# A change to a kernel

A Trainium2 kernel in raw Bass. Each change is traced through the code before it is run; then its result is given, and at the end why.

## The inputs

The reference program's inputs, by name, type and shape:

~~~text
x: float32 [1, 512, 512]
ctx_1024: float32 [1, 8192, 512]
itok_BxS_0_4095: int32 [1, 512]
itok_BxS2_1_4095: int32 [1, 8192]
L0_xattn_W_q: float32 [512, 512]
L0_xattn_b_q: float32 [512]
L0_xattn_W_kv: float32 [512, 1024]
L0_xattn_b_kv: float32 [1024]
L0_xattn_W_o: float32 [512, 512]
L0_xattn_b_o: float32 [512]
L0_attn_w_qkv: float32 [512, 1536]
L0_attn_w_o: float32 [512, 512]
L0_attn_log_scale: float32 [16]
L0_ffn_router_w: float32 [32, 512]
L0_ffn_router_bias: float32 [32]
L0_ffn_gate_w: float32 [32, 128, 512]
L0_ffn_up_w: float32 [32, 128, 512]
L0_ffn_down_w: float32 [32, 512, 128]
L0_ffn_sgate_w: float32 [512, 512]
L0_ffn_sup_w: float32 [512, 512]
L0_ffn_sdown_w: float32 [512, 512]
~~~

## The kernel

This version passes the check below. Parts that the changes do not touch are left out, as marked.

~~~python
import math
from contextlib import ExitStack
import concourse.bass as bass
from concourse import mybir
F32 = mybir.dt.float32
F32R = mybir.dt.float32r
I32 = mybir.dt.int32
ALU = mybir.AluOpType
ACT = mybir.ActivationFunctionType
AX = mybir.AxisListType.X
T = 512
D = 512
NKEY = 8192
NCH = 16
NE = 36
SCALE = 1.0 / math.sqrt(32.0)
EPS = 1e-5
MAGIC = 12582912.0
INV2PI = 0.15915494309189535
P2A = 6.28125
P2B = 0.0019350051879882812
P2C = 3.019915981956753e-07
HALF_PI = 1.5707963267948966
NEG = -1.0e30
class Engine:
    def __init__(self, e, sem):
        self.e, self.sem, self.n, self.seen = e, sem, 0, {}
    def wait(self, *marks):
        for m in marks:
            if m is None:
                continue
            if isinstance(m, list):
                self.wait(*m)
                continue
            sem, value = m
            if self.seen.get(id(sem), 0) < value:
                self.e.wait_ge(sem, value)
                self.seen[id(sem)] = value
    def sig(self, ins):
        self.n += 1
        ins.then_inc(self.sem, 1)
        return (self.sem, self.n)
    def last(self):
        return (self.sem, self.n) if self.n else None
class Lane:
    def __init__(self, sem):
        self.sem, self.n = sem, 0
    def dma(self, q, out, in_):
        out, in_ = (a.bitcast(F32) if a.dtype == F32R else a for a in (out, in_))
        q.e.dma_start(out, in_).then_inc(self.sem, 16)
        self.n += 16
        return (self.sem, self.n)
def build(nc, A, out):
    top = ExitStack()
    with top:
        def sem(name):
            return top.enter_context(nc.semaphore(name))
        PE = Engine(nc.tensor, sem("pe_done"))
        DV = Engine(nc.vector, sem("dve_done"))
        AC = Engine(nc.scalar, sem("act_done"))
        PL = Engine(nc.gpsimd, sem("pool_done"))
        SP = Engine(nc.sync, sem("sp_done"))
        lanes = []
        def lane(name):
            lanes.append(Lane(sem(name)))
            return lanes[-1]
        def stack():
            st = ExitStack()
            def sb(name, shape, dt=F32):
                return st.enter_context(nc.sbuf_tensor(name, shape, dt))
            return st, sb
        def barrier(but=()):
            marks = [x.last() for x in (PE, DV, AC, PL)] + [(l.sem, l.n) for l in lanes if l.n and l not in but]
            for x in (PE, DV, AC, PL, SP):
                x.wait(marks)
        def split(src, hi, lo, ready, free=None, lo_engine=None):
            AC.wait(ready, free)
            m = AC.sig(nc.scalar.copy(hi, src))
            x = lo_engine or DV
            x.wait(ready, free, m)
            return x.sig(x.e.tensor_tensor(lo, src, hi.bitcast(F32), ALU.subtract))
        def mm3(o, lh, ll, rh, rl, nk, first=True, last=True, between=None):
            for k in range(nk):
                for i, (a_, b_) in enumerate(((lh, rh), (lh, rl), (ll, rh))):
                    ins = nc.tensor.matmul(o, a_(k), b_(k), start=first and k + i == 0,
                                           stop=last and k == nk - 1 and i == 2)
                    if between and k + i < nk + 1:
                        between()
            return ins
        kscr = nc.dram_tensor("kscr", (4, NCH, 2, 128, 512), F32, kind="Internal").ap()
        vscr = nc.dram_tensor("vscr", (4, NCH, 128, 512), F32, kind="Internal").ap()
        cscr = nc.dram_tensor("cscr", (8, 2, 2, 16, 2, 512), F32, kind="Internal").ap()
        qscr = nc.dram_tensor("qscr", (4, 128, 4, 512), F32, kind="Internal").ap()
        wscr = nc.dram_tensor("wscr", (NE, 512), F32, kind="Internal").ap()
        PS = top.enter_context(nc.psum_tensor("PS", [128, 8, 512], F32))
# ... lines 96 to 99 left out
        X = sbp("X", [128, 4, 512])
# ... lines 101 to 104 left out
        hpi = sbp("hpi", [128, 1])
        l_c = lane("l_const")
        l_a = lane("l_a")
        l_b = lane("l_b")
        l_w = lane("l_w")
        t_const = l_c.dma(SP, ident[:, :], A["c_ident"])
        t_const = l_c.dma(SP, cst[:, :], A["cst"])
# ... lines 112 to 115 left out
        def warm(n, bank):
            for i in range(n):
                nc.tensor.matmul(PS[:, bank, 0:128], ident[:, :], ident[:, :], start=True, stop=True)
        def normalize(src, xn, t, ready):
            DV.wait(ready)
            m = DV.sig(nc.vector.bn_stats(st6[:, t, :], src[:, t, :]))
            DV.wait(m)
            m = DV.sig(nc.vector.bn_aggr(mv[:, t, :], st6[:, t, :]))
            AC.wait(m, t_eps)
            m = AC.sig(nc.scalar.activation(rstd[:, t:t + 1], mv[:, t, 1:2], ACT.Sqrt, bias=epst[:, 0:1]))
            DV.wait(m)
            m = DV.sig(nc.vector.reciprocal(rstd[:, t:t + 1], rstd[:, t:t + 1]))
            DV.wait(m)
            return DV.sig(nc.vector.tensor_scalar(xn[:, t, :], src[:, t, :], mv[:, t, 0:1], rstd[:, t:t + 1],
                                                  ALU.subtract, ALU.mult))
        def transpose_tile(xn, hT, lT, t, ready):
            PE.wait(ready, t_const)
            for c in range(4):
                ins = nc.tensor.transpose(PS[:, 4 + t, c * 128:(c + 1) * 128], xn[:, t, c * 128:(c + 1) * 128], ident[:, :])
            cols = slice(t * 128, (t + 1) * 128)
            return split(PS[:, 4 + t, :].rearrange("p (c n) -> p c n", c=4), hT[:, :, cols], lT[:, :, cols], PE.sig(ins))
        def transpose_split(blk, hT, lT, ready, free=None):
            PE.wait(ready, t_const, free)
            tr = []
            for c in range(4):
                for t in range(4):
                    ins = nc.tensor.transpose(PS[:, c, t * 128:(t + 1) * 128], blk(t, c), ident[:, :])
                tr.append(PE.sig(ins))
            done = []
            for c in range(4):
                done.append(split(PS[:, c, :], hT[:, c, :], lT[:, c, :], tr[c], free))
            return done
        cross, sbc = stack()
        nm = sbc("nm", [128, 16, 4])
        R = [sbc(f"R{i}", [128, 4, 512], F32R) for i in range(4)]
# ... lines 151 to 153 left out
        Wl = sbt("Wl", [128, 4, 1024], F32R)
        khd = [sbt(f"khd{i}", [128, 4, 768], F32R) for i in range(2)]
        kh = [x_[:, :, 0:512] for x_ in khd]
        kl = sbt("kl", [128, 4, 512], F32R)
        qe = sbt("qe", [128, 4, 512])
        s1, sb1 = stack()
        mpart = sb1("mpart", [128, 16, 4, NCH])
        qh = sb1("qh", [128, 4, 512], F32R)
        ql = sb1("ql", [128, 4, 512], F32R)
        rel = [sb1(f"rel{i}", [128, 2, 2, 256]) for i in range(2)]
        l_q = lane("l_q")
        def write_parts(q, ln, parts, first=0):
            for i, p_ in enumerate(parts):
                m_ = ln.dma(q, qscr[first + i], p_[:, :, :])
            return m_
        def Qs(p_, ix, cols=slice(0, 512)):
            x_ = (Wh, Wl)[ix // 8]
            o_ = ix % 8 * 512
            return x_[p_, o_ // 1024, o_ % 1024 + cols.start:o_ % 1024 + cols.stop]
        s1b, sbx = stack()
        y = [sbx(f"y{i}", [128, 4, 512]) for i in range(1)]
        yh, yl = R[0:2], R[2:4]
        kr = [sbx(f"kr{i}", [128, 4, 512]) for i in range(2)]
        ks, vo = cs2[:, 0, :, :], [cs2[:, 1, :, :]]
        cs = [sbx(f"cs{i}", [128, 2, 512]) for i in range(2)]
        ang = sbx("ang", [128, 1536])
        nn = sbx("nn", [128, 1536])
        cosv = sbx("cosv", [128, 1536])
        sinv = sbx("sinv", [128, 1536])
        wq, wk, wv, xn, qsw = y[0], vo[0], kr[1], ks, ks
        xh, xl, wqh, wql = yh[1], yl[1], kh[1], kl
        posi = sinv[:, :].bitcast(I32)
        l_wv = lane("l_wv")
        wkv_ = A["wkv"].rearrange("(k p) n -> p k n", p=128)
        t_wq = l_w.dma(SP, wq[:, :, :], A["wq"].rearrange("(k p) n -> p k n", p=128))
# ... lines 189 to 192 left out
        tp = l_b.dma(AC, posi[:, 1024:1536], A["pos_q"].to_broadcast([128, 512]))
        t_wk = lane("l_wk").dma(SP, wk[:, :, :], wkv_[:, :, 0:512])
        t_wv = l_wv.dma(SP, wv[:, :, :], wkv_[:, :, 512:1024])
        AC.wait(t_wq)
        m = AC.sig(nc.scalar.copy(wqh[:, :, :], wq[:, :, :]))
        PL.wait(t_wq, m)
        t_wqs = PL.sig(nc.gpsimd.tensor_tensor(wql[:, :, :], wq[:, :, :], wqh[:, :, :].bitcast(F32), ALU.subtract))
        PE.wait(t_const)
        warm(22, 7)
        t_n = [normalize(X, xn, t, t_x) for t in range(4)]
        t_q = [transpose_tile(xn, xh, xl, t, t_n[t]) for t in range(4)]
        t_wks = split(wk[:, :, :], Wh[:, :, 0:512], Wl[:, :, 0:512], t_wk)
        t_wvs = split(wv[:, :, :], Wh[:, :, 512:1024], Wl[:, :, 512:1024], t_wv, None, PL)
        DV.wait(tp, t_const)
        m = DV.sig(nc.vector.tensor_copy(ang[:, :], posi))
        DV.wait(m)
        DV.sig(nc.vector.tensor_scalar(ang[:, 0:1024], ang[:, 0:1024], cst[:, 0:1], None, ALU.mult))
        m = DV.sig(nc.vector.tensor_scalar(ang[:, 1024:1536], ang[:, 1024:1536], cst[:, 3:4], None, ALU.mult))
        DV.wait(m)
        m = DV.sig(nc.vector.tensor_scalar(nn[:, :], ang[:, :], INV2PI, MAGIC, ALU.mult, ALU.add))
        DV.wait(m)
        m = DV.sig(nc.vector.tensor_scalar(nn[:, :], nn[:, :], MAGIC, None, ALU.subtract))
        for part in (P2A, P2B, P2C):
            DV.wait(m)
            m = DV.sig(nc.vector.scalar_tensor_tensor(ang[:, :], nn[:, :], -part, ang[:, :], ALU.mult, ALU.add))
        DV.wait(m)
        m = DV.sig(nc.vector.tensor_scalar(ang[:, :], ang[:, :], 3.1415925, -3.1415925, ALU.min, ALU.max))
        t_ang = m
        l_t = lane("l_table")
        l_y = lane("l_y")
        SP.wait(t_wqs)
        t_y0 = l_y.dma(SP, y[0][:, :, :], A["y"][0].rearrange("p (k n) -> p k n", k=4))
        t_y0s = split(y[0][:, :, :], yh[0][:, :, :], yl[0][:, :, :], t_y0, None, PL)
        PE.wait(t_q, t_wqs)
        ev = []
        for g in range(4):
# ... lines 229 to 231 left out
            AC.wait(t_qp)
            ev.append(AC.sig(nc.scalar.activation(qe[:, g, :], PS[:, 4 + g, :], ACT.Identity, bias=cst[:, 8 + g:9 + g])))
        def swap(q, ln, dst, src):
            for r in range(0, 128, 32):
                ln.dma(q, dst[r:r + 16, :, :], src[r + 16:r + 32, :, :])
                m_ = ln.dma(q, dst[r + 16:r + 32, :, :], src[r:r + 16, :, :])
            return m_
        AC.wait(t_ang)
        m = AC.sig(nc.scalar.activation(cosv[:, :], ang[:, :], ACT.Abs))
        AC.sig(nc.scalar.activation(sinv[:, :], ang[:, :], ACT.Sin))
        AC.wait(m, t_eps)
        t_cs = AC.sig(nc.scalar.activation(cosv[:, :], cosv[:, :], ACT.Sin, scale=-1.0, bias=hpi[:, 0:1]))
        DV.wait(t_cs)
        DV.sig(nc.vector.tensor_scalar(nn[:, 0:1024], sinv[:, 0:1024], -1.0, None, ALU.mult))
        t_sgn = DV.sig(nc.vector.tensor_scalar(nn[:, 1024:1536], sinv[:, 1024:1536], cst[:, 20:21], None, ALU.mult))
        SP.wait(t_y0s)
        t_y1 = l_y.dma(SP, y[0][:, :, :], A["y"][1].rearrange("p (k n) -> p k n", k=4))
        SP.wait(ev, t_q)
        t_sw = swap(SP, l_q, qsw, qe)
        SP.wait(t_cs, t_sgn)
        for s in range(2):
            for hf in range(2):
                for t, src in ((0, cosv), (1, nn if s == 0 else sinv)):
                    t_cscr = l_t.dma(SP, cscr[:, hf, s, :, t, :], src[:, hf * 512:(hf + 1) * 512])
        cosq, sinq = cosv[:, 1024:1536], nn[:, 1024:1536]
        DV.wait(ev, t_cs, t_sgn, t_sw)
        for g in range(4):
            a = DV.sig(nc.vector.tensor_tensor(qe[:, g, :], qe[:, g, :], cosq, ALU.mult))
            b = DV.sig(nc.vector.tensor_tensor(qsw[:, g, :], qsw[:, g, :], sinq, ALU.mult))
            DV.wait(a, b)
            t_qrot = DV.sig(nc.vector.tensor_tensor(qe[:, g, :], qe[:, g, :], qsw[:, g, :], ALU.add))
        def query_parts():
            t_qs = split(qe[:, :, :], qh[:, :, :], ql[:, :, :], t_qrot)
            SP.wait(t_qs)
            return t_qs, write_parts(SP, l_q, (qh, ql))
        l_cs = [lane(f"l_cs{i}") for i in range(2)]
        l_sw = lane("l_sw")
        l_ko = lane("l_ko")
        l_vo = lane("l_vo")
        yin, yhm, ylm, csm = {}, {}, {}, {}
        k_use, kh_out, kl_out, v_out, khm, khd_m, kl_m = {}, {}, {}, {}, {}, {}, {}
        kev, ropes, ropes_done = {}, {}, {}
        maxfree, cycle, half = [None] * 3, [0], {}
        bank = [0, ev[2:4]]
        k_use[-1] = t_qp
        slot, events = [0], {}
        def at_slot(n, fn, *a_):
            events.setdefault(n, []).append((fn, a_))
        def tick():
            for fn, a_ in events.pop(slot[0], []):
                fn(*a_)
            slot[0] += 1
        def load_y(c):
            if c < NCH:
                SP.wait(yhm.get(c - 1), ylm.get(c - 1))
                yin[c] = l_y.dma(SP, y[0][:, :, :], A["y"][c].rearrange("p (k n) -> p k n", k=4))
        def load_cs(c):
            if c < NCH:
                SP.wait(ropes_done.get(c - 2))
                for r in range(0, 128, 32):
                    csm[c] = l_cs[c % 2].dma(SP, cs[c % 2][r:r + 32, :, :],
                                             cscr[c // 2, c % 2].rearrange("s f t n -> (s f) t n"))
        def y_high(c, k):
            AC.wait(yin[c], k_use.get(c - 2))
            yhm[c] = AC.sig(nc.scalar.copy(yh[c % 2][:, k, :], y[0][:, k, :]))
        def y_low(c):
            PL.wait(yin[c], k_use.get(c - 2), yhm[c])
            ylm[c] = PL.sig(nc.gpsimd.tensor_tensor(yl[c % 2][:, :, :], y[0][:, :, :], yh[c % 2][:, :, :].bitcast(F32),
                                                    ALU.subtract))
            load_y(c + 1)
        def rope(c):
            SP.wait(kev[c], t_qrot, ropes_done.get(c - 1))
            t_sw = swap(SP, l_sw, ks, kr[c % 2])
            PL.wait(kev[c], csm[c])
            cosb = cs[c % 2][:, 0, :]
            sinb = cs[c % 2][:, 1, :]
            PL.wait(t_sw)
            ropes[c] = []
            for g in range(4):
                a = PL.sig(nc.gpsimd.tensor_tensor(kr[c % 2][:, g, :], kr[c % 2][:, g, :], cosb, ALU.mult))
                b_ = PL.sig(nc.gpsimd.tensor_tensor(ks[:, g, :], ks[:, g, :], sinb, ALU.mult))
                PL.wait(a, b_)
                ropes[c].append(PL.sig(nc.gpsimd.tensor_tensor(kr[c % 2][:, g, :], kr[c % 2][:, g, :], ks[:, g, :], ALU.add)))
            ropes_done[c] = ropes[c][3]
            load_cs(c + 2)
        def key_high(c, g):
            x_ = khd[c % 2]
            AC.wait(ropes[c][g], max_last.get(c - 2), kh_out.get(c - 2))
            khm[c, g] = AC.sig(nc.scalar.copy(x_[:, g, 0:512], kr[c % 2][:, g, :]))
            DV.wait(ropes[c][g], max_last.get(c - 2))
            khd_m[c, g] = DV.sig(nc.vector.tensor_tensor(x_[:, g, 512:768], kr[c % 2][:, g, 0:256], kr[c % 2][:, g, 256:512],
                                                         ALU.subtract))
        def key_low(c):
            PL.wait(khm[c, 3], kl_out.get(c - 1))
            kl_m[c] = PL.sig(nc.gpsimd.tensor_tensor(kl[:, :, :], kr[c % 2][:, :, :], kh[c % 2][:, :, :].bitcast(F32),
                                                     ALU.subtract))
            SP.wait(khm[c, 3])
            kh_out[c] = l_ko.dma(SP, kscr[:, c, 0].rearrange("g p n -> p g n"), kh[c % 2][:, :, :])
            SP.wait(kl_m[c])
            kl_out[c] = l_ko.dma(SP, kscr[:, c, 1].rearrange("g p n -> p g n"), kl[:, :, :])
        def score_pairs(c, g, qp, which, left, right):
            for t in range(2):
                qt = 2 * qp + t
                for hd in range(4):
                    rows = slice(32 * hd, 32 * hd + 32)
                    keys = slice(256, 512) if hd // 2 == which else slice(512, 768)
                    o = PS[:, 2 * (left if hd // 2 == which else right) + hd % 2, t * 256:(t + 1) * 256]
                    ins = nc.tensor.matmul(o, qh[rows, g, qt * 128:(qt + 1) * 128], khd[c % 2][rows, g, keys],
                                           start=True, stop=True)
            return PE.sig(ins)
        def relu(i, b, m):
            AC.wait(m)
            return AC.sig(nc.scalar.activation(rel[i][:, :, :, :],
                                               PS[:, 2 * b:2 * b + 2, :].rearrange("p j (t n) -> p j t n", t=2), ACT.Relu))
        def larger(c, g, qp, hp, i, b, *marks):
            DV.wait(*marks)
            for j in range(2):
                for t in range(2):
                    m = DV.sig(nc.vector.tensor_tensor_reduce(
                        out=rel[i][:, j, t, :], in0=PS[:, 2 * b + j, t * 256:(t + 1) * 256], in1=rel[i][:, j, t, :],
                        scale=1.0, scalar=NEG, op0=ALU.add, op1=ALU.max,
                        accum_out=mpart[:, 4 * (2 * hp + j) + g, 2 * qp + t, c:c + 1]))
            return m
        def maxima_1(c, i):
            g, qp = i // 2, i % 2
            r = [(cycle[0] + j) % 3 for j in range(3)]
            PE.wait(t_qsplit, khm[c, g], khd_m[c, g], maxfree[r[0]], maxfree[r[1]])
            m = score_pairs(c, g, qp, 0, r[0], r[1])
            half[c, i] = r, relu(0, r[1], m)
        def maxima_2(c, i):
            g, qp = i // 2, i % 2
            r, t_r = half.pop((c, i))
            cycle[0] += 1
            PE.wait(maxfree[r[2]], t_r)
            max_last[c] = m = score_pairs(c, g, qp, 1, r[1], r[2])
            maxfree[r[2]] = t_l = relu(1, r[2], m)
            maxfree[r[1]] = larger(c, g, qp, 1, 0, r[1], m, t_r)
            maxfree[r[0]] = larger(c, g, qp, 0, 1, r[0], t_l)
        max_last = {}
        kp = [kh[0], kl, kh[1]]
        vt = [qe[:, i, :].rearrange("p (j n) -> p j n", j=4) for i in range(3)]
        l_qs = lane("l_qs")
        l_k = [lane(f"l_k{i}") for i in range(3)]
        l_v = [lane(f"l_v{i}") for i in range(3)]
        NB = 4 * NCH
        kin, vin, qk_use, pv_use = {}, {}, {}, {}
        def load_k(n):
            if n >= NB:
                return
            g, c = n // NCH, n % NCH
            i = n % 3
            SP.wait(pv_use.get(n - 3), qk_use.get(n - 3))
            for row, part in ((0, 0), (32, 0), (64, 1)):
                kin[n] = l_k[i].dma(SP, kp[i][row:row + 32, :, :], kscr[g, c, part].rearrange("(h p) n -> p h n", h=4))
            vin[n] = l_v[i].dma(SP, vt[i], vscr[g, c].rearrange("p (j n) -> p j n", j=4))
        yin[1], yhm[0], ylm[0] = t_y1, t_y0s, t_y0s
        SP.wait(t_cscr)
        load_cs(0)
        load_cs(1)
        PE.wait(ev, t_wks, t_wvs)
        AC.wait(t_wks, t_wvs)
        def at(u, m, fn, *a_):
            at_slot(12 * u + m, fn, *a_)
        for c in range(NCH):
            if c + 1 < NCH:
                for k in range(4):
                    at(8 * c + k, 4, y_high, c + 1, k)
                at(8 * c + 3, 4, y_low, c + 1)
            at(8 * c + 3, 11, rope, c)
            for g in range(4):
                at(8 * c + 8 + g, 8, key_high, c, g)
            at(8 * c + 11, 11, key_low, c)
            for i in range(8):
                at(8 * c + 9 + i, 2, maxima_1, c, i)
                at(8 * c + 9 + i, 7, maxima_2, c, i)
        for c in range(NCH):
            kev[c] = []
            for u in range(8):
                b = bank[0] % 2
                bank[0] += 1
                PE.wait(yhm[c], ylm[c], bank[1][b])
                H, L = yh[c % 2], yl[c % 2]
                if u < 4:
                    ins = mm3(PS[:, 6 + b, :], lambda k: Wh[:, k, u * 128:(u + 1) * 128],
                              lambda k: Wl[:, k, u * 128:(u + 1) * 128], lambda k: H[:, k, :], lambda k: L[:, k, :], 4,
                              between=tick)
                else:
                    j = u - 4
                    ins = mm3(PS[:, 6 + b, :], lambda k: H[:, k, j * 128:(j + 1) * 128],
                              lambda k: L[:, k, j * 128:(j + 1) * 128], lambda k: Wh[:, k, 512:1024],
                              lambda k: Wl[:, k, 512:1024], 4, between=tick)
                m = PE.sig(ins)
                k_use[c] = m
                AC.wait(m)
                if u < 4:
                    AC.wait(kl_m.get(c - 2))
                    m = AC.sig(nc.scalar.activation(kr[c % 2][:, u, :], PS[:, 6 + b, :], ACT.Identity,
                                                    bias=cst[:, 12 + u:13 + u]))
                    kev[c].append(m)
                else:
                    AC.wait(v_out.get(c - 1))
                    m = AC.sig(nc.scalar.copy(vo[0][:, :, (u - 4) * 128:(u - 3) * 128],
                                              PS[:, 6 + b, :].rearrange("p (g n) -> p g n", g=4)))
                bank[1][b] = m
                if c == 0 and u == 3:
                    t_qsplit, t_qout = query_parts()
                tick()
            SP.wait(m)
            v_out[c] = l_vo.dma(SP, vscr[:, c].rearrange("g p n -> p g n"), vo[0][:, :, :])
        while events:
            tick()
        SP.wait(k_use[NCH - 1], t_qout, kl_out[NCH - 1], max_last[NCH - 2])
        for i, w_ in enumerate((0, 1, 0)):
            for j, x_ in enumerate((Wh, Wl)):
                t_qst = l_qs.dma(SP, x_[32 * i:32 * i + 32, :, :].rearrange("p a b -> p (a b)")
                                 .rearrange("p (h m) -> p h m", h=2),
                                 qscr[w_].rearrange("(j h p) g n -> p j h (g n)", j=2, h=2)[:, j])
        load_k(0)
        load_k(1)
        PL.wait(max_last[NCH - 2], kl_out[NCH - 1])
        for i in range(2):
            PL.sig(nc.gpsimd.memset(kp[i][96:97, :, :].bitcast(F32), 1.0))
        DV.wait(DV.last())
        t_nm = DV.sig(nc.vector.tensor_reduce(nm[:, :, :], mpart[:, :, :, :], AX, ALU.max, negate=True))
        barrier([l_qs] + l_k + l_v)
        s1b.close()
        s1.close()
        s2, sb2 = stack()
        nmT = sb2("nmT", [16, 512], F32R)
        P = [sb2(f"P{i}", [128, 4, 512]) for i in range(4)]
        acc = [[sb2(f"acc{g}{i}", [128, 4, 512]) for i in range(2)] for g in range(2)]
        rec = sb2("rec", [128, 512])
        on = [sb2(f"on{i}", [128, 512]) for i in range(2)]
        pr2 = sb2("pr2", [128, 512])
        tm2 = sb2("tm2", [128, 512])
        n2 = sb2("n2", [128, 512])
        ex = sb2("ex", [128, 4])
        for qt in range(4):
            ins = nc.tensor.transpose(PS[0:16, 0, qt * 128:(qt + 1) * 128], nm[:, :, qt], ident[:, :])
        m = PE.sig(ins)
        warm(18, 1)
        AC.wait(m)
        t_nmT = AC.sig(nc.scalar.copy(nmT[:, :], PS[0:16, 0, :]))
        t_k1 = PL.sig(nc.gpsimd.memset(kp[2][96:97, :, :].bitcast(F32), 1.0))
        SP.wait(t_nmT)
        for j, x_ in enumerate((Wh, Wl)):
            t_qmx = l_q.dma(SP, x_[96:97, :, :], nmT[8 * j:8 * j + 8, :])
        t_pos = l_a.dma(SP, n2[:, :], A["c_pos"].to_broadcast([128, 512]))
        t_wo = l_w.dma(SP, acc[1][0][:, :, :], A["wo_x"].rearrange("(k p) n -> p k n", p=128))
        t_ex = AC.sig(nc.scalar.activation(ex[:, :], cst[:, 4:8], ACT.Exp))
        PL.wait(t_pos, t_ex, t_k1)
        def pool(ins):
            m_ = PL.sig(ins)
            PL.wait(m_)
            return m_
        pool(nc.gpsimd.tensor_scalar(pr2[:, :], n2[:, :], cst[:, 2:3], None, ALU.mult))
        for g in range(4):
            a = cs2[:, 1, g, :]
            pool(nc.gpsimd.tensor_scalar(a, pr2[:, :], ex[:, g:g + 1], None, ALU.mult))
            pool(nc.gpsimd.tensor_scalar(n2[:, :], a, INV2PI, MAGIC, ALU.mult, ALU.add))
            pool(nc.gpsimd.tensor_scalar(n2[:, :], n2[:, :], MAGIC, None, ALU.subtract))
            for part in (P2A, P2B, P2C):
                pool(nc.gpsimd.tensor_scalar(tm2[:, :], n2[:, :], part, None, ALU.mult))
                pool(nc.gpsimd.tensor_tensor(a, a, tm2[:, :], ALU.subtract))
            t_ang2 = pool(nc.gpsimd.tensor_scalar(a, a, 3.1415925, -3.1415925, ALU.min, ALU.max))
        spfree = [t_nmT, None, None]
        npair = 0
        Pfree, expm, accm = {}, {}, {}
        O, DEN = PS[:, 6, :], PS[:, 7, :]
# ... lines 501 to 505 left out
        def on_pe(kt):
            return kt % 8 == 7
        def denominators(g):
            PE.wait(accm[64 * g + 62], accm[64 * g + 61])
            for i in range(2):
                for hd in range(4):
                    ins = nc.tensor.matmul(PS[32 * hd:32 * hd + 32, 7, :], ones[:, :], acc[g % 2][i][:, hd, :],
                                           start=False, stop=i == 1)
            accfree[g % 2] = final[g] = PE.sig(ins)
        def outputs(g):
# ... lines 516 to 519 left out
            o = on[g % 2]
            m_ = DV.sig(nc.vector.tensor_tensor(o[:, :], o[:, :], rec[:, :], ALU.mult))
            DV.wait(m_)
            m_ = DV.sig(nc.vector.tensor_scalar(o[:, :], o[:, :], cst[:, 16 + g:17 + g], None, ALU.add))
            DV.wait(m_)
            m_ = DV.sig(nc.vector.tensor_copy(R[0][:, g, :], o[:, :]))
            DV.wait(m_)
            return free, DV.sig(nc.vector.tensor_tensor(R[1][:, g, :], o[:, :], R[0][:, g, :].bitcast(F32), ALU.subtract))
        onm = {}
        def scores(p):
# ... lines 530 to 539 left out
            if j == 3:
                qk_use[n] = m
            AC.wait(m, Pfree.get(s - 4), accm.get(s - 4))
            expm[s, pr] = spfree[b] = AC.sig(nc.scalar.activation(
                P[s % 4][:, 2 * pr:2 * pr + 2, :], PS[:, 2 * b:2 * b + 2, :], ACT.Exp, scale=SCALE))
        def add_up(s):
# ... lines 546 to 555 left out
            else:
                DV.wait(accm[before])
                accm[s] = DV.sig(nc.vector.tensor_tensor(a[:, :, :], a[:, :, :], P[s % 4][:, :, :], ALU.add))
        def values(z):
            n, j = z // 4, z % 4
            g, kt = z // 64, z % 64
            PE.wait(vin[n], expm[z, 0], expm[z, 1])
            if kt == 0:
                PE.wait(onm.get(g - 1))
            for hd in range(4):
                ins = nc.tensor.matmul(PS[32 * hd:32 * hd + 32, 6, :], vt[n % 3][:, j, 32 * hd:32 * hd + 32],
# ... lines 567 to 582 left out
        for p in range(2 * total):
            scores(p)
            if p % 2:
                add_up(p // 2)
                queue.append(p // 2)
                if p // 2 == 8:
                    t_wos = split(acc[1][0][:, :, :], R[2][:, :, :], R[3][:, :, :], t_wo, None, PL)
            if p % 3 < 2:
                continue
# ... lines 592 to 610 left out
        W = [sbe(f"We{i}", [128, 1536]) for i in range(3)]
        l_e = [lane(f"l_e{i}") for i in range(3)]
        rw = sbe("rw", [128, 4, 32])
        rwh = sbe("rwh", [128, 4, 32], F32R)
# ... lines 615 to 618 left out
        QK = [[sbq(f"QK{i}{w_}", [128, 4, 512], F32R) for w_ in "hl"] for i in range(2)]
        def project(extra, xn, hT, lT, between=None):
            if extra is not None:
                for qt in range(4):
                    m_ = DV.sig(nc.vector.tensor_tensor(X[:, qt, :], X[:, qt, :], extra, ALU.add))
                DV.wait(m_)
            norm, done = [], []
            for qt in range(6):
                if qt < 4:
# ... lines 628 to 630 left out
                    DV.wait(PE_m)
                    m_ = DV.sig(nc.vector.tensor_tensor(X[:, qt, :], X[:, qt, :], PS[:, qt, :], ALU.add))
                    norm.append(normalize(X, xn, qt, m_))
                if qt >= 4:
                    warm(6, 7)
                if qt >= 2:
                    done.append(transpose_tile(xn, hT, lT, qt - 2, norm[qt - 2]))
            return done, PE_m
        sz, sbw = stack()
# ... lines 640 to 647 left out
        mkr = sbw("mkr", [128, 256], F32R)
        l_m = lane("l_m")
        mxz = [sbw(f"mxz{i}", [128, 4, 128]) for i in range(2)]
        nmz = [sbw(f"nmz{i}", [128, 512], F32R) for i in range(2)]
        sw, sbv = stack()
        w3h = [sbv(f"w3h{i}", [128, 4, 512], F32R) for i in range(2)] + [R[2]]
        w3l = [sbv(f"w3l{i}", [128, 4, 512], F32R) for i in range(2)] + [R[3]]
        t = l_c.dma(SP, bo, A["b_o"].to_broadcast([128, 512]))
        DV.wait(t)
        t_mask = l_m.dma(SP, mask, A["c_mask"])
        l_w3 = [lane(f"l_w3{i}") for i in range(3)]
        t_w3 = [l_w3[p_].dma(SP, w3[p_][:, :, :], A["w_qkv"].rearrange("(k p) n -> p k n", p=128)[:, :, p_ * 512:(p_ + 1) * 512])
                for p_ in range(3)]
        AC.wait(t_ang2)
        m = AC.sig(nc.scalar.activation(cs2[:, 0, :, :], cs2[:, 1, :, :], ACT.Abs))
        AC.wait(m, t_eps)
        AC.sig(nc.scalar.activation(cs2[:, 1, :, :], cs2[:, 1, :, :], ACT.Sin))
        t_sin = AC.sig(nc.scalar.activation(cs2[:, 0, :, :], cs2[:, 0, :, :], ACT.Sin, scale=-1.0, bias=hpi[:, 0:1]))
        def split_w3(p_, free=None):
            return split(w3[p_][:, :, :], w3h[p_][:, :, :], w3l[p_][:, :, :], t_w3[p_], free, PL)
        t_ws = [split_w3(0)]
        t_xT, t_used = project(bo, xn2, R[0], R[1])
        t_ws += [split_w3(1), split_w3(2, t_used)]
        DV.wait(t_sin)
        t_cs2 = DV.sig(nc.vector.tensor_scalar(cs2[:, 1, :, :], cs2[:, 1, :, :], cst[:, 20:21], None, ALU.mult))
        for i in range(2):
            t_mxz = PL.sig(nc.gpsimd.memset(mxz[i][:, :, :], 0.0))
        AC.wait(t_const)
        AC.sig(nc.scalar.copy(idr[:, :], ident[:, :]))
        AC.sig(nc.scalar.activation(onr[:, :], ident[:, :], ACT.Identity, scale=0.0, bias=1.0))
        AC.wait(t_mask)
        t_mkr = AC.sig(nc.scalar.copy(mkr[:, :], mask))
        evs, hl2, rot, hi = {}, {}, {}, {}
        halves = [(i + 16) % 32 for i in range(32)]
        def rotate(part, g):
            x, y_ = qk[part][:, g, :], xsw[part][:, g, :]
            DV.wait(evs[part][g], t_cs2, t_xT)
            a_ = DV.sig(nc.vector.stream_shuffle(y_, x, halves))
            DV.wait(a_)
            a_ = DV.sig(nc.vector.tensor_tensor(x, x, cs2[:, 0, g, :], ALU.mult))
            b_ = DV.sig(nc.vector.tensor_tensor(y_, y_, cs2[:, 1, g, :], ALU.mult))
            DV.wait(a_, b_)
            rot[part, g] = DV.sig(nc.vector.tensor_tensor(x, x, y_, ALU.add))
        def parts(part, g):
            AC.wait(rot[part, g])
            hi[part, g] = AC.sig(nc.scalar.copy(QK[part][0][:, g, :], qk[part][:, g, :]))
        def low_part(part, g):
            DV.wait(hi[part, g], rot[part, g])
            hl2[part, g] = DV.sig(nc.vector.tensor_tensor(QK[part][1][:, g, :], qk[part][:, g, :],
                                                          QK[part][0][:, g, :].bitcast(F32), ALU.subtract))
        rows = [slice(32 * hd, 32 * hd + 32) for hd in range(4)]
        mred, t_nmt, t_nmz, st_use = {}, {}, {}, {}
        pairfree = [None] * 4
        turn = [0]
        def row_maxima(g, qt, hp, b):
            w = 128 * (qt + 1)
            PE.wait(hi[0, g], hi[1, g], pairfree[b], t_mkr)
            for hd in (2 * hp, 2 * hp + 1):
                nc.tensor.matmul(PS[:, 2 * b + hd % 2, 0:w], QK[0][0][rows[hd], g, qt * 128:(qt + 1) * 128],
                                 QK[1][0][rows[hd], g, 0:w], start=True, stop=False)
            for hd in (2 * hp, 2 * hp + 1):
                ins = nc.tensor.matmul(PS[:, 2 * b + hd % 2, w - 128:w], idr[:, :], mkr[:, 0:128], start=False, stop=True)
            DV.wait(PE.sig(ins), t_nmt.get(g - 2), t_mxz)
            pairfree[b] = mred[g] = DV.sig(nc.vector.tensor_reduce(
                mxz[g % 2][:, qt, 64 * hp:64 * hp + 64:32], PS[:, 2 * b:2 * b + 2, 0:w], AX, ALU.max, negate=True))
        early = [(g, qt, hp) for g in range(2) for qt in (3, 2, 1, 0) for hp in range(2)]
        def between_values():
            if slots[0] >= 18 and slots[0] % 3 == 2 and early:
                row_maxima(*early.pop(0), turn[0] % 2)
                turn[0] += 1
            slots[0] += 1
        slots = [0]
        for part in range(3):
            PE.wait(t_ws[part], t_xT)
            evs[part] = []
            for u in range(4):
# ... lines 724 to 738 left out
                else:
                    ins = nc.scalar.copy((qk[1] if part == 1 else V2)[:, u, :], o)
                evs[part].append(AC.sig(ins))
                if part < 2:
                    rotate(part, u)
# ... lines 744 to 753 left out
        t_wo = l_w.dma(SP, qk[0][:, :, :], A["w_o"].rearrange("(k p) n -> p k n", p=128))
        l_r = lane("l_router")
        l_r.dma(SP, rw[:, :, :], A["router_w"].rearrange("(k p) n -> p k n", p=128))
        t_rw = l_r.dma(SP, rb[:, :], A["router_b"].to_broadcast([128, 32]))
# ... lines 758 to 766 left out
        def shifts(g):
            b = 2
            PE.wait(mred[g], pairfree[b])
            for qt in range(4):
                ins = nc.tensor.transpose(PS[:, 2 * b, qt * 128:(qt + 1) * 128], mxz[g % 2][:, qt, :], ident[:, :])
            t_nmt[g] = PE.sig(ins)
            AC.wait(t_nmt[g], st_use.get(g - 2))
            pairfree[b] = t_nmz[g] = AC.sig(nc.scalar.copy(nmz[g % 2][:, :], PS[:, 2 * b, :]))
        pfree, ex2, bursts = {}, {}, []
        def scores(g, j):
            n = len(bursts)
            bursts.append((g, j))
            w = 512 - 128 * j
            bs = (0, 1)
            PE.wait(t_nmz[g], hl2[0, g], hl2[1, g], pairfree[0], pairfree[1])
            o = [PS[:, 2 * bs[hd // 2] + hd % 2, 0:w] for hd in range(4)]
            for i, (kp_, qp_) in enumerate(((0, 0), (1, 0), (0, 1))):
                for hd in range(4):
                    nc.tensor.matmul(o[hd], QK[1][kp_][rows[hd], g, j * 128:(j + 1) * 128],
# ... lines 786 to 788 left out
            for hd in range(4):
                ins = nc.tensor.matmul(o[hd][:, 0:128], idr[:, :], mkr[:, 128:256], start=False, stop=True)
                if hd % 2:
                    st_use[g] = m = PE.sig(ins)
                    b = bs[hd // 2]
                    AC.wait(m, pfree.get(n - 3))
                    pairfree[b] = ex2[n] = AC.sig(nc.scalar.activation(
                        Pt[n % 3][:, hd - 1:hd + 1, 0:w], PS[:, 2 * b:2 * b + 2, 0:w], ACT.Exp))
        t_at, oc_free, t_wos = {}, {}, []
        def values(n):
            g, j = bursts[n]
            w = 512 - 128 * j
            PE.wait(ex2[n], oc_free.get(g - 1), pairfree[3])
            for hd in range(4):
                nc.tensor.matmul(PS[rows[hd], 6, 128 * j:512], V2[:, j, 128 * g + 32 * hd:128 * g + 32 * hd + 32],
# ... lines 804 to 808 left out
            if j == 3:
                AC.wait(m, t_at.get(g - 2))
                c_ = AC.sig(nc.scalar.copy(oc[g % 2][:, :], PS[:, 6, :]))
                DV.wait(m)
                r_ = DV.sig(nc.vector.reciprocal(rc[g % 2][:, :], PS[:, 7, :]))
                oc_free[g] = [c_, r_]
                DV.wait(c_, r_)
                m = DV.sig(nc.vector.tensor_tensor(oc[g % 2][:, :], oc[g % 2][:, :], rc[g % 2][:, :], ALU.mult))
                t_at[g] = split(oc[g % 2][:, :], R[0][:, g, :], R[1][:, g, :], m)
        for i, x_ in enumerate(early):
            row_maxima(*x_, i % 4 if i < len(early) - 4 else i % 3)
        shifts(0)
        late = {g: [(g + 2, qt, hp) for qt in (0, 1, 2, 3) for hp in range(2)] for g in range(2)}
        for g in range(4):
            for j in range(4):
# ... lines 824 to 833 left out
                if g == 2:
                    t_wos.append(split(qk[0][:, j, :], R[2][:, j, :], R[3][:, j, :], t_wo, t_v, PL))
            if g == 2:
                t_rws = split(rw[:, :, :], rwh[:, :, :], rwl[:, :, :], t_rw)
# ... lines 838 to 859 left out
        hl_ = [sbm(f"hl{i}", [128, 512], F32R) for i in range(2)]
        l_wb = [lane(f"l_wb{i}") for i in range(3)]
        win, wbin, es, dn, hm, sgm, um = {}, {}, {}, {}, {}, {}, {}
        def load_e(e):
            if e >= NE:
                return
            SP.wait(es.get(e - 3))
            win[e] = l_e[e % 3].dma(SP, W[e % 3][:, :], A["w_e"][e])
        def load_wb(e):
            if e >= NE:
                return
            SP.wait(hm.get(e - 3))
            wbin[e] = l_wb[e % 3].dma(SP, wb[e % 3][:, :], wscr[e:e + 1, :].to_broadcast([128, 512]))
        def split_e(e):
            if e < NE:
                es[e] = split(W[e % 3][:, :], Eh[e % 4][:, :], El[e % 4][:, :], win[e], dn.get(e - 4), PL)
        for e in range(3):
            win[e] = (l_e[e].sem, l_e[e].n)
        t_wT0 = PL.sig(nc.gpsimd.memset(wT[:, :], 1.0))
        PE.wait(t_rws, t_xT)
        m = PE.sig(mm3(PS[0:32, 0, :], lambda k: rwh[:, k, :], lambda k: rwl[:, k, :],
# ... lines 881 to 890 left out
        for t in range(4):
            m = DV.sig(nc.vector.tensor_tensor(lg[:, t, :], PS[:, 1, t * 32:(t + 1) * 32], rb[:, :], ALU.add))
        DV.wait(m)
        m = DV.sig(nc.vector.tensor_reduce(col[:, :, 0], lg[:, :, :], AX, ALU.max, negate=True))
# ... lines 895 to 901 left out
        for t in range(4):
            m = DV.sig(nc.vector.tensor_scalar(sc[:, t, :], sc[:, t, :], col[:, t, 2:3], None, ALU.mult))
        DV.wait(m)
        for t in range(4):
            m = DV.sig(nc.vector.max(m8[:, t, :], sc[:, t, :]))
        DV.wait(m)
        m = DV.sig(nc.vector.tensor_reduce(col[:, :, 3], m8[:, :, 0:4], AX, ALU.add))
        DV.wait(m)
        m = DV.sig(nc.vector.tensor_scalar(col[:, :, 3], col[:, :, 3], 1e-12, None, ALU.max))
# ... lines 911 to 924 left out
        def weights_out():
            PE.wait(t_rp)
            for t in range(4):
                ins = nc.tensor.transpose(PS[0:32, 0, t * 128:(t + 1) * 128], rp[:, t, :], ident[:, :])
            m = PE.sig(ins)
            AC.wait(m, t_wT0)
            m = AC.sig(nc.scalar.copy(wT[0:32, :], PS[0:32, 0, :]))
            SP.wait(m)
            t_ws = l_c.dma(SP, wscr, wT[:, :])
            return t_ws
        PE.wait(t_xT)
        def weigh(e):
            x = hf_[e % 2][:, :]
            DV.wait(um[e], wbin[e])
            m_ = DV.sig(nc.vector.tensor_tensor(x, x, wb[e % 3][:, :], ALU.mult))
            hm[e] = split(x, hh[e % 2][:, :], hl_[e % 2][:, :], m_, dn.get(e - 2))
        for e in range(NE + 2):
            if e < NE:
                if e >= 1:
                    split_e(e + 1)
                H, L = Eh[e % 4], El[e % 4]
                PE.wait(es[e])
                marks = []
                for i in range(2):
                    PE.wait(um.get(e - 2))
                    ins = mm3(PS[:, 4 + 2 * (e % 2) + i, :],
                              lambda k: H[:, i * 512 + k * 128:i * 512 + (k + 1) * 128],
# ... lines 952 to 958 left out
                G, U = PS[:, 4 + 2 * (e % 2), :], PS[:, 5 + 2 * (e % 2), :]
                AC.wait(marks[0], hm.get(e - 2))
                sgm[e] = AC.sig(nc.scalar.activation(sg[e % 2][:, :], G, ACT.Silu))
                DV.wait(sgm[e], marks[1], hm.get(e - 2))
                um[e] = DV.sig(nc.vector.tensor_tensor(hf_[e % 2][:, :], sg[e % 2][:, :], U, ALU.mult))
                load_e(e + 3)
# ... lines 965 to 967 left out
            if e >= 2:
                z = e - 2
                PE.wait(hm[z])
                H, L = Eh[z % 4][:, 1024:1536], El[z % 4][:, 1024:1536]
# ... lines 972 to 982 left out
        SP.wait([(l.sem, l.n) for l in lanes if l.n])
# ... lines 984 to 987 left out
INV_FREQ = None
def kernel(**inputs):
# ... lines 990 to 993 left out
    I = {k: np.asarray(v) for k, v in inputs.items()}
# ... lines 995 to 1044 left out
    for name, a in ar.items():
        a = np.ascontiguousarray(a)
        feed["in_" + name] = a
        A[name] = nc.dram_tensor("in_" + name, a.shape, _mybir.dt.from_np(a.dtype), kind="ExternalInput").ap()
    out = nc.dram_tensor("out_0", (1, 512, 512), _mybir.dt.float32, kind="ExternalOutput").ap()
# ... lines 1050 to 1053 left out
~~~

## The check

Each version is built for the chip and then run in the instruction-level simulator with its race detector on. The run must end, and the outputs must be finite and agree with the reference within bounds. A version can fail by a data race, a semaphore race, a deadlock, NaN or inf, wrong values, a read of memory that it has not written, or a refusal by the build. The simulator fills memory that was never written with NaN and refuses most reads of bytes that still belong to an earlier tile.

## Change 1, to the kernel above

~~~diff
--- before.py
+++ after.py
@@ -265,12 +265,12 @@
             SP.wait(t_qs)
             return t_qs, write_parts(SP, l_q, (qh, ql))
         l_cs = [lane(f"l_cs{i}") for i in range(2)]
-        l_sw = lane("l_sw")
         l_ko = lane("l_ko")
         l_vo = lane("l_vo")
         yin, yhm, ylm, csm = {}, {}, {}, {}
         k_use, kh_out, kl_out, v_out, khm, khd_m, kl_m = {}, {}, {}, {}, {}, {}, {}
-        kev, ropes, ropes_done = {}, {}, {}
+        kev, ropes = {}, {}
+        halves = [(i + 16) % 32 for i in range(32)]
         maxfree, cycle, half = [None] * 3, [0], {}
         bank = [0, ev[2:4]]
         k_use[-1] = t_qp
@@ -287,7 +287,7 @@
                 yin[c] = l_y.dma(SP, y[0][:, :, :], A["y"][c].rearrange("p (k n) -> p k n", k=4))
         def load_cs(c):
             if c < NCH:
-                SP.wait(ropes_done.get(c - 2))
+                SP.wait(ropes.get((c - 2, 3)))
                 for r in range(0, 128, 32):
                     csm[c] = l_cs[c % 2].dma(SP, cs[c % 2][r:r + 32, :, :],
                                              cscr[c // 2, c % 2].rearrange("s f t n -> (s f) t n"))
@@ -299,28 +299,23 @@
             ylm[c] = PL.sig(nc.gpsimd.tensor_tensor(yl[c % 2][:, :, :], y[0][:, :, :], yh[c % 2][:, :, :].bitcast(F32),
                                                     ALU.subtract))
             load_y(c + 1)
-        def rope(c):
-            SP.wait(kev[c], t_qrot, ropes_done.get(c - 1))
-            t_sw = swap(SP, l_sw, ks, kr[c % 2])
-            PL.wait(kev[c], csm[c])
-            cosb = cs[c % 2][:, 0, :]
-            sinb = cs[c % 2][:, 1, :]
-            PL.wait(t_sw)
-            ropes[c] = []
-            for g in range(4):
-                a = PL.sig(nc.gpsimd.tensor_tensor(kr[c % 2][:, g, :], kr[c % 2][:, g, :], cosb, ALU.mult))
-                b_ = PL.sig(nc.gpsimd.tensor_tensor(ks[:, g, :], ks[:, g, :], sinb, ALU.mult))
-                PL.wait(a, b_)
-                ropes[c].append(PL.sig(nc.gpsimd.tensor_tensor(kr[c % 2][:, g, :], kr[c % 2][:, g, :], ks[:, g, :], ALU.add)))
-            ropes_done[c] = ropes[c][3]
-            load_cs(c + 2)
+        def rope(c, g):
+            x, z, ct = kr[c % 2][:, g, :], ks[:, g, :], cs[c % 2]
+            DV.wait(kev[c][g], t_qrot, ropes.get((c - 1, g)))
+            m = DV.sig(nc.vector.stream_shuffle(z, x, halves))
+            PL.wait(m, csm[c])
+            a = PL.sig(nc.gpsimd.tensor_tensor(x, x, ct[:, 0, :], ALU.mult))
+            b_ = PL.sig(nc.gpsimd.tensor_tensor(z, z, ct[:, 1, :], ALU.mult))
+            PL.wait(a, b_)
+            ropes[c, g] = PL.sig(nc.gpsimd.tensor_tensor(x, x, z, ALU.add))
+            PL.wait(ropes[c, g], max_last.get(c - 2))
+            khd_m[c, g] = PL.sig(nc.gpsimd.tensor_tensor(khd[c % 2][:, g, 512:768], x[:, 0:256], x[:, 256:512], ALU.subtract))
+            if g == 3:
+                load_cs(c + 2)
         def key_high(c, g):
             x_ = khd[c % 2]
-            AC.wait(ropes[c][g], max_last.get(c - 2), kh_out.get(c - 2))
+            AC.wait(ropes[c, g], max_last.get(c - 2), kh_out.get(c - 2))
             khm[c, g] = AC.sig(nc.scalar.copy(x_[:, g, 0:512], kr[c % 2][:, g, :]))
-            DV.wait(ropes[c][g], max_last.get(c - 2))
-            khd_m[c, g] = DV.sig(nc.vector.tensor_tensor(x_[:, g, 512:768], kr[c % 2][:, g, 0:256], kr[c % 2][:, g, 256:512],
-                                                         ALU.subtract))
         def key_low(c):
             PL.wait(khm[c, 3], kl_out.get(c - 1))
             kl_m[c] = PL.sig(nc.gpsimd.tensor_tensor(kl[:, :, :], kr[c % 2][:, :, :], kh[c % 2][:, :, :].bitcast(F32),
@@ -394,16 +389,16 @@
             at_slot(12 * u + m, fn, *a_)
         for c in range(NCH):
             if c + 1 < NCH:
-                for k in range(4):
-                    at(8 * c + k, 4, y_high, c + 1, k)
-                at(8 * c + 3, 4, y_low, c + 1)
-            at(8 * c + 3, 11, rope, c)
+                for k, (u, m) in enumerate(((0, 9), (1, 4), (1, 9), (2, 4))):
+                    at(8 * c + u, m, y_high, c + 1, k)
+                at(8 * c + 2, 4, y_low, c + 1)
             for g in range(4):
-                at(8 * c + 8 + g, 8, key_high, c, g)
-            at(8 * c + 11, 11, key_low, c)
+                at(8 * c + g + 1, 10, rope, c, g)
+                at(8 * c + g + 5, 4, key_high, c, g)
+            at(8 * c + 8, 5, key_low, c)
             for i in range(8):
-                at(8 * c + 9 + i, 2, maxima_1, c, i)
-                at(8 * c + 9 + i, 7, maxima_2, c, i)
+                at(8 * c + 6 + i, 2, maxima_1, c, i)
+                at(8 * c + 6 + i, 7, maxima_2, c, i)
         for c in range(NCH):
             kev[c] = []
             for u in range(8):
@@ -678,7 +673,6 @@
         AC.wait(t_mask)
         t_mkr = AC.sig(nc.scalar.copy(mkr[:, :], mask))
         evs, hl2, rot, hi = {}, {}, {}, {}
-        halves = [(i + 16) % 32 for i in range(32)]
         def rotate(part, g):
             x, y_ = qk[part][:, g, :], xsw[part][:, g, :]
             DV.wait(evs[part][g], t_cs2, t_xT)
~~~

### Trace

1. Hunks in order.
- Lane `l_sw` and dict `ropes_done` go. `ropes` is now keyed `(c, g)`. `halves` moves up to this scope.
- `load_cs` waits on `ropes.get((c - 2, 3))`; it touches `cs[c % 2]`.
- `rope(c)` becomes `rope(c, g)`: a VectorE `stream_shuffle` from `kr` to `ks` replaces the DMA swap, and the `khd` columns 512:768 subtraction moves from VectorE to GpSimd.
- `key_high` keeps only the ScalarE copy.
- Slots move: `y_high` and `y_low` within units 8c..8c+2, `rope` at 8c+g+1, `key_high` at 8c+g+5, `key_low` at 8c+8, maxima at 8c+6+i.
- The later `halves` definition goes.

2. Ticks per unit. `mm3` calls `between` when `k + i < 5`: 3 at k=0, 3 at k=1, 3 at k=2, 2 at k=3, so 11. The final `tick()` makes 12, matching `12 * u + m`. Slots m=0..10 run inside the matmuls of unit u, before its evacuation is issued.

3. Does `kev[c][g]` exist when `rope(c, g)` runs? Chunk 0, g=0 runs in unit 1, m=10; `kev[0]` got its entry after unit 0's matmuls. g=3 runs in unit 4, after unit 3's append. Chunk 7 has the same offsets from unit 56, and chunk 15 from unit 120. The lookup always succeeds.

4. Is the shuffle the same permutation? `swap` wrote rows r..r+15 from r+16..r+31 and the reverse. `halves` is `(i + 16) % 32`, its own inverse, applied within 32 partitions, so the same rows meet. `kr` and `ks` are F32 in SBUF, [128,512] slices starting at partition 0. `rotate` issues the same form of instruction with the same list, still visible in `build`. The values agree with the sign table in `cscr`.

5. Waits removed with the old `rope`: SP on `kev[c]`, `t_qrot`, `ropes_done[c-1]`; PL on `kev[c]`, `csm[c]`, `t_sw`. The new DV wait covers `kev[c][g]`, `t_qrot` and `ropes.get((c - 1, g))`. PL waits `m, csm[c]`. PL overwrites `x` only after the shuffle read it, and `m` also carries the AC write because DV waited for it.

6. Could the shuffle overwrite a live `ks`? For c=0, `ks` was `xn` and then `qsw`. Its last reader is the fourth rotated sum, signalled as `t_qrot`, and the DV queue waits for that signal. The q-side DMA into `qsw` was waited through `t_sw` before those sums. For c≥1 the previous reader of slice g is the PL sum `ropes[c-1, g]`, which is waited. That reuse is ordered.

7. New PL subtraction. It reads both halves of `x` after `PL.wait(ropes[c, g], ...)`, so the warning about Q7 cores not being ordered between instructions is met as well. The operands are SBUF only. Output dtype F32R is already written by GpSimd for `kl`. The old reader of `khd[c % 2]` columns 512:768 is chunk c-2's scores: their last call is at unit 8c-3, before `rope(c,0)` at 8c+1, so `max_last.get(c - 2)` is the final mark. For c=1, `wqh` lies only in columns 0:512, which this write avoids.

8. Can AC refill `kr[c % 2]` while the moved subtraction still reads it? AC waits `kl_m.get(c - 2)`, issued at unit 8c-8. That PL count exceeds the counts of every `khd_m[c-2, g]`, the last of which was issued at unit 8c-12, and the semaphore cannot reach it without their increments. `key_low` also waits `khm[c-2, 3]`, so the ScalarE copies are finished. The refill follows all of them.

9. Scores lookups. `maxima_1(c, 0)` at unit 8c+6, m=2 needs `khm[c, 0]`, issued at 8c+5, m=4. i=2 is at 8c+8 against 8c+6; i=6 is at 8c+12 against 8c+8. `khd_m` comes earlier still. `PE.wait(t_qsplit, khm[c, g], khd_m[c, g], ...)` names both writers. For chunk 0, `t_qsplit` is set after unit 3 and first used in unit 6. Chunk c ends at 8c+13 and chunk c+1 starts at 8c+14, so the `cycle` and `half` sequence stays unmixed.

10. PSUM with earlier scores: `cycle` starts with r=[0,1,2], banks 0..5, while the projection uses 6 and 7. Banks 4 and 5 had AC readers in `ev`; PE waits `ev` before the loop. Later reuse goes through `maxfree` and, within a cycle, `t_r`, unchanged.

11. Moved `y` splits. In chunk 0, `y_high(1, k)` waits `yin[1]=t_y1` and `k_use[-1]=t_qp`, so `xh` in `yh[1]` is no longer read. For c=5, `y_high(6, 0)` at unit 40, m=9 takes `k_use[4]`, already the value after unit 39. `y_low` shares slot (2,4) with the last `y_high` and is registered after it, so `yhm` is the fourth mark. `load_y(c + 2)` waits both. Chunk c+1 needs these marks at unit 8c+8, later than 8c+2.

12. `key_high` and `key_low`. `key_high(c, 3)` runs at 8c+8, m=4 and `key_low` at m=5, so `khm[c, 3]` exists. Overwriting `kh` needs PE (`max_last`), DMA (`kh_out`) and the PL low-part read finished; the last comes from the AC wait on `kl_m[c-2]` during units 0..3 of chunk c. `kl` waits `kl_out[c-1]`; at c=0 its former `wql` reads precede kev[0] on PE.

13. Tables: `load_cs(c + 2)` comes once, after `ropes[c, 3]` is stored. That mark follows every multiply reading `cs[c % 2]`, and `csm[c]` is the lane total of four DMAs.

14. Deadlock? Each mark passed to a wait was returned by an instruction already emitted, so emission order itself satisfies all queues. Example: PE at unit 6 needs `khm[0,0]` (unit 5), needing `ropes[0,0]` and the shuffle (unit 1), needing kev[0][0] (unit 0). Nothing points forward.

15. Tail. Chunk 15's scores run to unit 133 through `while events`. `kl_out[15]` is the whole `l_ko` total, covering `kh_out[14]` too. `load_k(0)` and `load_k(1)` write `kh[0]` and `kl` after `max_last[14]`; `kh[1]` and `khd[1]` stay untouched until the barrier. No remaining printed line names `l_sw` or `ropes_done`. Partly omitted later functions are not judged.

16. Weighing: no fault was met. The riskiest new access is the GpSimd write of `khd[..., 512:768]` with its read of `kr`; `PL.wait(ropes[c, g], max_last.get(c - 2))` closes the write, and `AC.wait(kl_m.get(c - 2))` closes the refill. The forecast is that the version passes.

Verdict before the run: it passes the check (chance of passing: 90 in 100).

### Result

The version failed with a semaphore race.

~~~text
SemaphoreRace: SP (I-1102) increments semaphore 116:l_ko from 32 to 48 and is not ordered after Pool (I-1100)'s wait for it >= 32, which can be met by SP (I-628) (incremented it to 16), SP (I-630) (incremented it to 32) and also by SP (I-630) (incremented it to 32) and this update: on hardware the wait may pass after either.
~~~

## Trying a fix

In `key_low(1)`, Pool waits for `kl_out[0]`, which is `l_ko` at 32. `kh_out[0]` and `kl_out[0]` bring the count to 16 and 32; `kh_out[1]` brings it to 48. Before that last DMA, SP waits only for `khm[1, 3]`, a mark that does not depend on `kl_out[0]`. Its increments can mix with unfinished ones of `kl_out[0]` and meet Pool's wait too early. Deleting `t_sw = swap(SP, l_sw, ks, kr[c % 2])` set this off: `rope(1)` issued that swap on SP after `key_low(0)`, and its completion fed `ropes[1]`, `khm[1, 3]` and SP. A repair can order each `kh_out[c]` after `kl_out[c - 1]`. Waiting on SP just before the DMA does this directly; the printed `l_y`, `l_cs` and `l_vo` reuses already carry such marks through their consumers.

~~~diff
--- before.py
+++ after.py
@@ -321,5 +321,5 @@
             kl_m[c] = PL.sig(nc.gpsimd.tensor_tensor(kl[:, :, :], kr[c % 2][:, :, :], kh[c % 2][:, :, :].bitcast(F32),
                                                      ALU.subtract))
-            SP.wait(khm[c, 3])
+            SP.wait(khm[c, 3], kl_out.get(c - 1))
             kh_out[c] = l_ko.dma(SP, kscr[:, c, 0].rearrange("g p n -> p g n"), kh[c % 2][:, :, :])
             SP.wait(kl_m[c])
~~~

The increment to 48 now follows SP's wait for 32, so it follows every increment that Pool's wait counts; later chunks repeat this. The awaited DMA is already issued and depends on nothing later, so no deadlock is added. `AC.wait` on `kh_out[c - 2]` comes after `ropes[c, g]`, which follows Pool's wait for `kl_out[c - 2]`. Remaining risk is an order that the deleted swap also supplied elsewhere, or an omitted line; it looks small. Chance of passing: 86 in 100.

The patched version passed the check.

The run confirms that ordering SP after `kl_out.get(c - 1)` clears the race and that nothing it hid fails the check; the patched version was not run on a chip. The patch cures the fault: `kh_out[c]` is not issued while `kl_out[c - 1]` is in flight, and SP issues nothing else while it stands at that wait. Issuing `kh_out[c]` after `SP.wait(kl_m[c])` would also order it, after Pool's wait; that was not tested.

## Why change 1 failed

An increment that a wait did not count is safe when it is ordered after the wait or after the increments that the wait counted. Neither held.

The same two `l_ko` lines stand in the passing kernel, where the swap protected them. The Trainium skill's DMA page makes each semaphore increment a write that lands after all earlier writes of its SDMA engine. Both transfers should use all 16 engines (16 and 128 partitions), so the full swap count likely implied 32.

A chip can be harmed (not run). The same page warns that two in-flight DMAs on one semaphore can fill the count early; Pool could then overwrite `kl` while `kl_out[0]` still reads it.

The trace in hindsight. Step 12 went wrong: "`kl` waits `kl_out[c-1]`" took the value 32 as proof that this one DMA had finished, without asking which other DMA increments `l_ko`. Step 5 listed the waits removed with `rope(c)`, including `t_sw`, yet only asked whether `kr` and `ks` stayed protected. It did not ask what else a later SP DMA's completion had ordered.

Walking SP from `key_low(0)` at unit 8 to `key_low(1)` at unit 16 shows the gap. `load_y(3)`, `load_cs(3)` and `v_out[1]` are issued in between, but nothing leading to `khm[1, 3]` waits on them. `csm[1]`, `yin[2]` and `v_out[0]` were issued before `kl_out[0]`.

Step 14 tested deadlock only. No step asked whether a wait below a DMA lane's final total could be met by a later DMA's increments, so step 16's "no fault was met" was wrong. Step 15's use of the full `l_ko` total was sound, since all increments are needed to reach it.

To carry over. When a change removes DMAs and the wait on them, check every lane that more than one DMA increments. Where something waits for a count below the lane's total, and nothing it waited for before already proves that count, each later increment must be ordered after that wait or after the increments that it counted.
